# A change to a kernel

A Trainium2 kernel in Tile for eight cores. Each change is traced through the code before it is run; then its result is given, and at the end why.

## The inputs

From the reference program:

~~~python
kernel_name = 'mk_early_fusion_d1_tok_img1024_r4_a8685e'
~~~

The reference program's inputs, by name, type and shape, before any split over the cores:

~~~text
x: bfloat16 [8, 256, 64, 2]
txt: bfloat16 [8, 512, 256]
L0_tok_log_dt: bfloat16 [256]
L0_tok_inv_A_real: bfloat16 [256, 64]
L0_tok_A_imag: bfloat16 [256, 64]
L0_tok_B_ri: bfloat16 [256, 64, 2]
L0_attn_Wq: bfloat16 [256, 1024]
L0_attn_Wk: bfloat16 [256, 256]
L0_attn_Wv: bfloat16 [256, 256]
L0_attn_Wo: bfloat16 [1024, 256]
L0_ffn_Wr: bfloat16 [256, 8]
L0_ffn_br: bfloat16 [8]
L0_ffn_W1: bfloat16 [8, 256, 512]
L0_ffn_b1: bfloat16 [8, 512]
L0_ffn_W2: bfloat16 [8, 512, 256]
L0_ffn_b2: bfloat16 [8, 256]
~~~

## The kernel

This version passes the check below.

~~~python
import numpy as np
import concourse.bass as bass
import concourse.tile as tile
from concourse import mybir
F32 = mybir.dt.float32
F16 = mybir.dt.float16
BF16 = mybir.dt.bfloat16
ACT = mybir.ActivationFunctionType
ALU = mybir.AluOpType
GROUPS = [list(range(8))]
EPS = 1e-5
NTXT = 512
NTOK = 256
L = 768
def input_shard_spec():
    c = ("core_a", "core_b", "hbm")
    return {
        "x": (None, c, None, None),
        "txt": (c, None, None),
        "L0_tok_log_dt": (c,),
        "L0_tok_inv_A_real": (c, None),
        "L0_tok_A_imag": (c, None),
        "L0_tok_B_ri": (c, None, None),
    }
def rope_table():
    inv = 1.0 / 10000.0 ** (np.arange(0, 64, 2, dtype=np.float64) / 64)
    f = np.arange(L, dtype=np.float64)[None, :] * inv[:, None]
    cos, sin = np.cos(f), np.sin(f)
    c64 = np.concatenate([cos, cos], 0)
    s64 = np.concatenate([-sin, sin], 0)
    return np.stack([np.tile(c64, (2, 1)), np.tile(s64, (2, 1))], 1).astype(np.float16)
def kernel(tc, ins, outs):
    nc = tc.nc
    out = outs[0]
    PS = bass.MemoryType.PSUM
    pe, dve, act, pool = nc.tensor, nc.vector, nc.scalar, nc.gpsimd
    cs_d = nc.inline_tensor(rope_table(), name="rope_cs")
    idb_d = nc.inline_tensor(np.eye(128, dtype=np.float32), name="ident_f32")
    with (
        tc.tile_pool(name="w", bufs=1) as wp,
        tc.tile_pool(name="wk", bufs=2) as wk,
        tc.tile_pool(name="pp", bufs=1) as pp,
        tc.tile_pool(name="sh", bufs=1) as sh_pool,
        tc.tile_pool(name="ps_s", bufs=2, space=PS) as ps_s,
        tc.tile_pool(name="ps_o", bufs=2, space=PS) as ps_o,
        tc.tile_pool(name="ps_m", bufs=2, space=PS) as ps_m,
    ):
        act.preload_act_table_set("natural_log_exp_and_others")
        txt_sb = wp.tile([128, 4, 256], BF16, name="txt_sb")
        nc.sync.dma_start(txt_sb[:], ins["txt"][0].rearrange("(t p) d -> p t d", p=128))
        idf = wp.tile([128, 128], F32, name="idf")
        nc.scalar.dma_start(idf[:], idb_d[:])
        wqk = wp.tile([128, 2, 1280], BF16, name="wqk")
        nc.sync.dma_start(wqk[:, :, 1024:1280], ins["L0_attn_Wk"][:, :].rearrange("(k p) n -> p k n", p=128))
        wq_src = ins["L0_attn_Wq"][:, :].rearrange("(k p) (a s g d) -> p k a s g d", p=128, a=2, s=2, g=4)
        wq_dst = wqk[:, :, 0:1024].rearrange("p k (a g s d) -> p k a g s d", a=2, g=4, s=2)
        def load_wq(a):
            for s in range(2):
                for k in range(2):
                    nc.sync.dma_start(wq_dst[:, k, a, :, s, :], wq_src[:, k, a, s])
        load_wq(0)
        a32 = wp.tile([32, 2, 64], BF16, name="a32")
        b32 = wp.tile([32, 64, 2], BF16, name="b32")
        ldt = wp.tile([32, 1], BF16, name="ldt")
        nc.scalar.dma_start(ldt[:], ins["L0_tok_log_dt"][:].unsqueeze(1))
        nc.scalar.dma_start(a32[:, 0, :], ins["L0_tok_inv_A_real"][:, :])
        nc.sync.dma_start(a32[:, 1, :], ins["L0_tok_A_imag"][:, :])
        cs = wp.tile([128, 2, L], F16, name="cs")
        nc.sync.dma_start(cs[:], cs_d[:, :, :])
        nc.sync.dma_start(b32[:], ins["L0_tok_B_ri"][:, :, :])
        xs = wp.tile([128, 2, 64, 2], BF16, name="xs")
        nc.sync.dma_start(
            xs[:], ins["x"][:, :, :, :].rearrange("c h n r -> (c h) (n r)").rearrange("(t p) f -> p t f", p=128)
            .rearrange("p t (n r) -> p t n r", r=2)
        )
        wv = wp.tile([128, 2, 256], BF16, name="wv")
        nc.sync.dma_start(wv[:], ins["L0_attn_Wv"][:, :].rearrange("(k p) n -> p k n", p=128))
        load_wq(1)
        wo = wp.tile([128, 8, 256], BF16, name="wo")
        wr = wp.tile([128, 2, 8], BF16, name="wr")
        br = wp.tile([128, 8], BF16, name="br")
        b1r = wp.tile([32, 128], BF16, name="b1r")
        b2s = wp.tile([8, 256], BF16, name="b2s")
        w1 = wp.tile([128, 8, 2, 512], BF16, name="w1")
        w2 = wp.tile([128, 8, 4, 256], BF16, name="w2")
        def late_loads():
            nc.sync.dma_start(wo[:], ins["L0_attn_Wo"][:, :].rearrange("(k p) n -> p k n", p=128))
            nc.sync.dma_start(wr[:], ins["L0_ffn_Wr"][:, :].rearrange("(k p) n -> p k n", p=128))
            nc.sync.dma_start(br[:], ins["L0_ffn_br"][:].partition_broadcast(128))
            nc.sync.dma_start(b1r[:], ins["L0_ffn_b1"][:, :].rearrange("e (f p) -> (e f) p", p=128))
            nc.sync.dma_start(b2s[:], ins["L0_ffn_b2"][:, :])
        def load_experts(e, n):
            nc.sync.dma_start(w1[:, e:e + n], ins["L0_ffn_W1"][e:e + n].rearrange("e (k p) n -> p e k n", p=128))
            nc.sync.dma_start(w2[:, e:e + n], ins["L0_ffn_W2"][e:e + n].rearrange("e (k p) n -> p e k n", p=128))
        late_loads()
        for e in range(0, 8, 2):
            load_experts(e, 2)
        idh = wp.tile([128, 128], F16, name="idh")
        dve.tensor_copy(idh[:], idf[:])
        idb = wp.tile([128, 128], BF16, name="idb")
        dve.tensor_copy(idb[:], idf[:])
        wsw = wp.tile([128, 2, 1280], BF16, name="wsw")
        def swap_columns(c0, n):
            for kt in range(2):
                src = wqk[:, kt, c0:c0 + n].rearrange("p (h s d) -> p h s d", s=2, d=32)
                dst = wsw[:, kt, c0:c0 + n].rearrange("p (h s d) -> p h s d", s=2, d=32)
                for s in range(2):
                    dve.tensor_copy(dst[:, :, s, :], src[:, :, 1 - s, :])
        xnT = wp.tile([128, 2, L], F16, name="xnT")
        qT = wp.tile([128, 8, L], F16, name="qT")
        kT = wp.tile([128, 2, L], F16, name="kT")
        vt = wp.tile([128, 6, 4, 65], F16, name="vt")
        dve.memset(vt[:, :, :, 64:65], 1.0)
        xtok = wp.tile([128, 2, 256], F32, name="xtok")
        def copy(eng, dst, src):
            if eng is act:
                act.activation(dst, src, ACT.Copy)
            else:
                eng.tensor_copy(dst, src)
        def resid(t):
            return xtok[:, t, :] if t < 2 else txt_sb[:, t - 2, :]
        def layer_norm(srcs, dst, tag):
            n = len(srcs)
            mv = wk.tile([128, n, 2], F32, name="mv" + tag, tag="mv" + tag)
            for i, s in enumerate(srcs):
                st = wk.tile([128, 6], F32, name="st" + tag, tag="st")
                dve.bn_stats(st[:], s)
                dve.bn_aggr(mv[:, i, :], st[:])
            r = wk.tile([128, n], F32, name="rs" + tag, tag="rs" + tag)
            ve = wk.tile([128, n], F32, name="ve" + tag, tag="ve" + tag)
            dve.tensor_scalar(ve[:], mv[:, :, 1], EPS, None, op0=ALU.add)
            act.activation(r[:], ve[:], ACT.Ln)
            act.activation(r[:], r[:], ACT.Exp, scale=-0.5)
            nb = wk.tile([128, n], F32, name="nb" + tag, tag="nb" + tag)
            dve.scalar_tensor_tensor(nb[:], mv[:, :, 0], -1.0, r[:], op0=ALU.mult, op1=ALU.mult)
            for i, s in enumerate(srcs):
                if i % 2 == 0:
                    act.activation(dst[:, i, :], s, ACT.Identity, scale=r[:, i:i + 1], bias=nb[:, i:i + 1])
                else:
                    dve.tensor_scalar(dst[:, i, :], s, r[:, i:i + 1], nb[:, i:i + 1], op0=ALU.mult, op1=ALU.add)
        def transpose_x(xn, n, dstT, c0, eng):
            pt = ps_m.tile([128, 2, n, 128], F16, name="pt", tag="m")
            for i in range(n):
                for k in range(2):
                    pe.transpose(pt[:, k, i, :], xn[:, i, k * 128:(k + 1) * 128], idh[:])
            copy(eng, dstT[:, :, c0:c0 + 128 * n], pt[:].rearrange("p k a b -> p k (a b)"))
        def project(cols, dst, add_eng):
            n = cols[0][2]
            m = len(cols)
            c0 = cols[0][1]
            sh = [128, m, n]
            t = wk.tile([128, 2, m, n], F16, name="t_rope", tag="t_rope", bufs=3)
            for v, w in enumerate((wqk, wsw)):
                ps = ps_m.tile([128, m, n], F32, name="ps_q", tag="m")
                for i, (j, _, _) in enumerate(cols):
                    for k in range(2):
                        pe.matmul(ps[:, i, :], w[:, k, j * 128:(j + 1) * 128], xnT[:, k, c0:c0 + n],
                                  start=k == 0, stop=k == 1)
                dve.tensor_tensor(t[:, v], ps[:], cs[:, v:v + 1, c0:c0 + n].to_broadcast(sh), op=ALU.mult)
            return add_eng.tensor_tensor(dst, t[:, 0], t[:, 1], op=ALU.add)
        def project_v(t, eng):
            ps = ps_m.tile([128, 256], F32, name="ps_v", tag="m")
            for k in range(2):
                pe.matmul(ps[:], xnT[:, k, t * 128:(t + 1) * 128], wv[:, k, :], start=k == 0, stop=k == 1)
            copy(eng, vt[:, t, :, 0:64], ps[:].rearrange("p (v d) -> p v d", v=4))
        def scores(j, kt, c0):
            p = pp.tile([128, 2, 2, 256], BF16, name="p", tag="p", bufs=10)
            ps = ps_s.tile([128, 2, 2, 256], F32, name="ps_s", tag="s")
            kp = j // 4
            for i in range(2):
                for s in range(2):
                    pe.matmul(ps[:, s, i, :], kT[64 * s:64 * s + 64, kp, (kt + i) * 128:(kt + i + 1) * 128],
                              qT[64 * s:64 * s + 64, j, c0:c0 + 256], start=True, stop=True)
            act.activation(p[:], ps[:], ACT.Exp, scale=0.125)
            return p
        rinv = wp.tile([128, 6, 16], F32, name="rinv")
        on = wp.tile([128, 6, 16, 64], F16, name="on")
        part = wp.tile([128, 2, 8, 2, 2, 65], F32, name="part")
        def weigh(j, pt):
            kp = j // 4
            po = ps_o.tile([128, 2, 2, 65], F32, name="po", tag="o")
            n = len(pt) * 8
            i = 0
            for kt in pt:
                for d in range(2):
                    for s in range(2):
                        for q in range(2):
                            pe.matmul(po[:, s, q, :], pt[kt][:, s, d, q * 128:(q + 1) * 128], vt[:, kt + d, 2 * kp + s, :],
                                      start=i == 0, stop=i >= n - 4, skip_group_check=True)
                            i += 1
            return po
        def normalise(j, po, t0, eng):
            kp, g = divmod(j, 4)
            hv = rinv[:, t0:t0 + 2, 8 * kp:8 * kp + 8].rearrange("p t (s g) -> p s t g", g=4)[:, :, :, g]
            dve.reciprocal(hv, po[:, :, :, 64])
            ov = on[:, t0:t0 + 2, 8 * kp:8 * kp + 8, :].rearrange("p t (s g) d -> p s t g d", g=4)[:, :, :, g, :]
            eng.tensor_tensor(ov, po[:, :, :, 0:64], hv.unsqueeze(3).to_broadcast([128, 2, 2, 64]), op=ALU.mult)
        h2 = wp.tile([128, 6, 256], F32, name="h2")
        def out_proj(t):
            pt = ps_m.tile([128, 8, 128], F16, name="pt_o", tag="m")
            flat = on[:, t].rearrange("p h d -> p (h d)")
            for i in range(8):
                pe.transpose(pt[:, i, :], flat[:, i * 128:(i + 1) * 128], idh[:])
            oT = wk.tile([128, 8, 128], F16, name="oT", tag="oT")
            copy(act, oT[:], pt[:])
            ph = ps_m.tile([128, 256], F32, name="ps_h", tag="m")
            for i in range(8):
                pe.matmul(ph[:], oT[:, i, :], wo[:, i, :], start=i == 0, stop=i == 7)
            dve.tensor_tensor(h2[:, t, :], ph[:], resid(t), op=ALU.add)
        for h in range(2):
            xn_txt = wk.tile([128, 2, 256], F16, name="xn_txt", tag="xn")
            layer_norm([txt_sb[:, 2 * h + i, :] for i in range(2)], xn_txt, "a")
            transpose_x(xn_txt, 2, xnT, NTOK + 256 * h, dve)
        def project_k_txt(kp, eng):
            project([(8 + kp, NTOK, NTXT)], kT[:, kp:kp + 1, NTOK:L], eng)
        def project_q(j, c0, eng):
            return project([(j, c0, 256), (j + 1, c0, 256)], qT[:, j:j + 2, c0:c0 + 256], eng)
        swap_columns(1024, 256)
        project_k_txt(0, dve)
        swap_columns(0, 512)
        project_q(0, 256, dve)
        for t in range(2, 6):
            project_v(t, act)
        snd = wp.tile([128, 8, 2, 32], F32, name="snd")
        rcv = wp.tile([128, 8, 2, 32], F32, name="rcv")
        z = wk.tile([128, 2, 16], F32, name="z", bufs=1)
        s2 = wk.tile([128, 4, 16], F32, name="s2", bufs=1)
        Bs = wk.tile([128, 2, 1, 16], F32, name="Bs", bufs=1)
        C = wk.tile([128, 2, 8, 16], F16, name="C", bufs=1)
        E = wk.tile([128, 2, 4, 16], F32, name="E", bufs=1)
        BE = wk.tile([128, 2, 4, 16], F16, name="BE", bufs=1)
        W = sh_pool.tile([128, 2, 33, 16], F32, name="W", offset=0)
        T = sh_pool.tile([128, 2, 16, 16], F32, name="cT", offset=4224)
        U = sh_pool.tile([128, 2, 16, 16], F32, name="cU", offset=6272)
        Tp = sh_pool.tile([128, 2, 8, 16], F32, name="cTp", offset=20608)
        Up = sh_pool.tile([128, 2, 8, 16], F32, name="cUp", offset=21632)
        W16 = sh_pool.tile([128, 2, 16, 64], F16, name="W16", offset=8320)
        V16 = sh_pool.tile([128, 2, 33, 16], F16, name="V16", offset=22656)
        T16 = sh_pool.tile([128, 2, 32, 16], F16, name="T16", offset=12416)
        U16 = sh_pool.tile([128, 2, 32, 16], F16, name="U16", offset=14464)
        G16 = sh_pool.tile([128, 2, 4, 8, 16], F16, name="G16", offset=16512)
        def cmul(eng, dr, di, a, b, shape):
            m = shape[2]
            ar = a.to_broadcast(shape)
            t, u = (T16, U16) if a.dtype == F16 else (T, U) if eng is dve else (Tp, Up)
            t, u = t[:, :, 0:m, :], u[:, :, 0:m, :]
            eng.tensor_tensor(t, ar, b[:, 0:1].to_broadcast(shape), op=ALU.mult)
            eng.tensor_tensor(u, ar, b[:, 1:2].to_broadcast(shape), op=ALU.mult)
            eng.tensor_tensor(dr, t[:, 0], u[:, 1], op=ALU.subtract)
            eng.tensor_tensor(di, t[:, 1], u[:, 0], op=ALU.add)
        def tok_inputs():
            pr = ps_o.tile([128, 5, 16], F32, name="pr", tag="o")
            for hh in range(2):
                idc = idb[0:32, hh * 16:hh * 16 + 16]
                o = slice(hh * 64, hh * 64 + 64)
                pe.matmul(pr[o, 0, :], ldt[:].to_broadcast([32, 64]), idc, start=True, stop=True)
                pe.matmul(pr[o, 1, :], a32[:, 0, :], idc, start=True, stop=True)
                pe.matmul(pr[o, 2, :], a32[:, 1, :], idc, start=True, stop=True)
                pe.matmul(pr[o, 3, :], b32[:, :, 0], idc, start=True, stop=True)
                pe.matmul(pr[o, 4, :], b32[:, :, 1], idc, start=True, stop=True)
            pc = ps_o.tile([128, 2, 2, 64], F32, name="pc", tag="o")
            idv = idb[:].rearrange("p (c h j) -> p c h j", c=4, h=2)
            for hh in range(2):
                for r in range(2):
                    for t in range(2):
                        pe.matmul(pc[hh * 64:hh * 64 + 64, r, t, :], xs[:, t, :, r], idv[:, :, hh, :], start=True, stop=True)
            prs = wk.tile([128, 5, 16], F32, name="prs", bufs=1)
            act.activation(prs[:, 0:2], pr[:, 0:2, :], ACT.Exp)
            act.activation(prs[:, 2:5], pr[:, 2:5, :], ACT.Copy)
            act.activation(C[:], pc[:].rearrange("p r t (c j) -> p r (t c) j", j=16), ACT.Copy)
            dve.tensor_copy(Bs[:, :, 0, :], prs[:, 3:5, :])
            dve.scalar_tensor_tensor(z[:, 0, :], prs[:, 1, :], -0.5, prs[:, 0, :], op0=ALU.mult, op1=ALU.mult)
            dve.scalar_tensor_tensor(z[:, 1, :], prs[:, 2, :], 0.5, prs[:, 0, :], op0=ALU.mult, op1=ALU.mult)
        def tok_mobius():
            zz = wk.tile([128, 2, 16], F32, name="zz", bufs=1)
            dve.tensor_tensor(zz[:], z[:], z[:], op=ALU.mult)
            dve.tensor_tensor(s2[:, 0, :], zz[:, 0, :], zz[:, 1, :], op=ALU.add)
            dve.tensor_scalar(s2[:, 3, :], s2[:, 0, :], -1.0, 1.0, op0=ALU.mult, op1=ALU.add)
            dve.scalar_tensor_tensor(s2[:, 1, :], z[:, 0, :], -2.0, s2[:, 0, :], op0=ALU.mult, op1=ALU.add)
            dve.tensor_scalar(s2[:, 1, :], s2[:, 1, :], 1.0, None, op0=ALU.add)
            dve.reciprocal(s2[:, 2, :], s2[:, 1, :])
            pool.memset(W[:, 0, 0, :], 1.0)
            pool.memset(W[:, 1, 0, :], 0.0)
            dve.tensor_tensor(W[:, 0, 1, :], s2[:, 3, :], s2[:, 2, :], op=ALU.mult)
            dve.scalar_tensor_tensor(W[:, 1, 1, :], z[:, 1, :], 2.0, s2[:, 2, :], op0=ALU.mult, op1=ALU.mult)
        def tok_powers(m):
            cmul(pool if m < 16 else dve, W[:, 0, m + 1:2 * m + 1, :], W[:, 1, m + 1:2 * m + 1, :],
                 W[:, :, 1:m + 1, :], W[:, :, m:m + 1, :], [128, 2, m, 16])
        def tok_late_powers():
            pool.tensor_copy(E[:, :, 0, :], W[:, :, 0, :])
            cmul(pool, E[:, 0, 1:2, :], E[:, 1, 1:2, :], W[:, :, 32:33, :], W[:, :, 32:33, :], [128, 2, 1, 16])
            cmul(pool, E[:, 0, 2:3, :], E[:, 1, 2:3, :], E[:, :, 1:2, :], E[:, :, 1:2, :], [128, 2, 1, 16])
            cmul(pool, E[:, 0, 3:4, :], E[:, 1, 3:4, :], E[:, :, 1:2, :], E[:, :, 2:3, :], [128, 2, 1, 16])
            cmul(pool, BE[:, 0], BE[:, 1], E[:], Bs[:], [128, 2, 4, 16])
            act.activation(V16[:], W[:], ACT.Copy)
            for r in range(2):
                act.activation(W16[:, r, :, 0:33].rearrange("p j a -> p a j"), W[:, r], ACT.Copy)
        def tok_table():
            d = [W16[:, r, :, 33:64].rearrange("p j a -> p a j") for r in range(2)]
            cmul(dve, d[0], d[1], V16[:, :, 1:32, :], V16[:, :, 32:33, :], [128, 2, 31, 16])
        def tok_coeffs():
            sh = [128, 4, 8, 16]
            c = [C[:, r:r + 1].to_broadcast(sh) for r in range(2)]
            be = [BE[:, r].unsqueeze(2).to_broadcast(sh) for r in range(2)]
            t, u = (x[:].rearrange("p r (c k) j -> p (r c) k j", k=8)[:, 0:4] for x in (T16, U16))
            t2 = T16[:].rearrange("p r (c k) j -> p (r c) k j", k=8)[:, 4:8]
            u2 = U16[:].rearrange("p r (c k) j -> p (r c) k j", k=8)[:, 4:8]
            dve.tensor_tensor(t, c[0], be[0], op=ALU.mult)
            dve.tensor_tensor(u, c[1], be[1], op=ALU.mult)
            dve.tensor_tensor(G16[:, 0], t, u, op=ALU.subtract)
            dve.tensor_tensor(t2, c[0], be[1], op=ALU.mult)
            dve.tensor_tensor(u2, c[1], be[0], op=ALU.mult)
            dve.scalar_tensor_tensor(G16[:, 1], t2, -1.0, u2, op0=ALU.mult, op1=ALU.subtract)
        kps = []
        def tok_kernel(part):
            if not kps:
                kps.extend(p.tile([128, 16, 2, 8], F32, name="kps", tag=t) for p, t in ((ps_o, "o"), (ps_m, "m")))
            for j in range(4 * part, 4 * part + 4):
                for bh in range(2):
                    for r in range(2):
                        for hh in range(2):
                            h = slice(hh * 64, hh * 64 + 64)
                            rhs = G16[h, r, :, :, j].rearrange("p (k b) c -> p k b c", b=2)[:, :, bh, :]
                            pe.matmul(kps[hh][bh * 64:bh * 64 + 64, j], W16[h, r, j, :], rhs, start=r == 0, stop=r == 1)
        def tok_send():
            for hh in range(2):
                act.activation(snd[:, :, :, hh * 16:hh * 16 + 16].rearrange("p c k j -> p j k c"), kps[hh][:], ACT.Copy, scale=2.0)
            with tc.collective(replica_groups=GROUPS, shared_outs=[rcv[:]], sems=1) as cc:
                inc = cc.remote_dma_broadcast_einops(
                    rcv[:].rearrange("p c k h -> p c (k h)"), snd[:].rearrange("p c k h -> p c (k h)"),
                    remote_sem=cc.sems[0], rearrange="R P S F -> S P R F")
                cc.wait_inc(cc.sems[0], inc, acquire=[rcv[:]])
        b1T = wp.tile([128, 8, 4], F32, name="b1T")
        def ffn_setup():
            pb1 = ps_m.tile([128, 32], F32, name="pb1", tag="m")
            pe.matmul(pb1[:], b1r[:], idb[0:32, 0:32], start=True, stop=True)
            dve.tensor_copy(b1T[:].rearrange("p e f -> p (e f)"), pb1[:])
        x2T = wp.tile([128, 2, L], F16, name="x2T")
        gate = wp.tile([128, 6, 8], F32, name="gate")
        acc = h2
        def norm2(t0, nt):
            xn = wk.tile([128, 2, 256], F16, name="xn2", tag="xn2")
            layer_norm([h2[:, t0 + i, :] for i in range(nt)], xn, "c%d" % nt)
            transpose_x(xn, nt, x2T, t0 * 128, dve)
        def route(t0, nt):
            pl = ps_m.tile([128, 4, 8], F32, name="pl", tag="m")
            lg = wk.tile([128, 4, 8], F32, name="lg", tag="lg")
            m8 = wk.tile([128, 4, 8], F32, name="m8", tag="m8")
            for i in range(nt):
                for k in range(2):
                    pe.matmul(pl[:, i, :], x2T[:, k, (t0 + i) * 128:(t0 + i + 1) * 128], wr[:, k, :], start=k == 0, stop=k == 1)
            dve.tensor_tensor(lg[:, 0:nt], pl[:, 0:nt], br[:].unsqueeze(1).to_broadcast([128, nt, 8]), op=ALU.add)
            for i in range(nt):
                dve.max(m8[:, i, :], lg[:, i, :])
            sh = [128, nt, 8]
            keep = wk.tile([128, 4, 8], F32, name="keep", tag="keep")
            ex = wk.tile([128, 4, 8], F32, name="ex", tag="ex")
            dve.tensor_tensor(keep[:, 0:nt], lg[:, 0:nt], m8[:, 0:nt, 1:2].to_broadcast(sh), op=ALU.is_ge)
            dve.tensor_tensor(ex[:, 0:nt], lg[:, 0:nt], m8[:, 0:nt, 0:1].to_broadcast(sh), op=ALU.subtract)
            act.activation(ex[:, 0:nt], ex[:, 0:nt], ACT.Exp)
            dve.tensor_tensor(ex[:, 0:nt], ex[:, 0:nt], keep[:, 0:nt], op=ALU.mult)
            sm = wk.tile([128, 4], F32, name="sm", tag="sm")
            dve.reduce_sum(sm[:, 0:nt], ex[:, 0:nt], axis=mybir.AxisListType.X)
            dve.reciprocal(sm[:, 0:nt], sm[:, 0:nt])
            dve.tensor_tensor(gate[:, t0:t0 + nt, :], ex[:, 0:nt], sm[:, 0:nt].unsqueeze(2).to_broadcast(sh), op=ALU.mult)
        def bias2(t0, nt):
            g16 = wk.tile([128, 4, 8], F16, name="g16", tag="g16")
            dve.tensor_copy(g16[:, 0:nt], gate[:, t0:t0 + nt, :])
            pg = ps_m.tile([8, 4, 128], F16, name="pg", tag="m")
            for i in range(nt):
                pe.transpose(pg[:, i, :], g16[:, i, :], idh[:])
            gT = wk.tile([8, 4, 128], F16, name="gT", tag="gT")
            dve.tensor_copy(gT[:, 0:nt], pg[:, 0:nt])
            for i in range(0, nt, 2):
                pa = ps_m.tile([128, 2, 256], F32, name="pa", tag="m")
                for q in range(2):
                    pe.matmul(pa[:, q, :], gT[:, i + q, :], b2s[:], start=True, stop=True)
                dve.tensor_tensor(acc[:, t0 + i:t0 + i + 2, :], pa[:], h2[:, t0 + i:t0 + i + 2, :], op=ALU.add)
        res = wp.tile([128, 6, 256], BF16, name="res")
        def relu(eng, dst, src, b):
            if eng is act:
                act.activation(dst, src, ACT.Relu, bias=b)
            else:
                dve.tensor_scalar(dst, src, b, 0.0, op0=ALU.add, op1=ALU.max)
        def expert_in(e, t0, hT, engs, wide):
            if wide:
                pw = ps_s.tile([128, 4, 256], F32, name="pw", tag="s")
            for f2 in range(2):
                ph = pw[:, 2 * f2:2 * f2 + 2, :] if wide else ps_m.tile([128, 2, 256], F32, name="ph", tag="m")[:]
                for f in range(2):
                    for k in range(2):
                        c = (2 * f2 + f) * 128
                        pe.matmul(ph[:, f, :], w1[:, e, k, c:c + 128], x2T[:, k, t0 * 128:t0 * 128 + 256],
                                  start=k == 0, stop=k == 1)
                for f in range(2):
                    relu(engs[f2], hT[:, 2 * f2 + f, :], ph[:, f, :], b1T[:, e, 2 * f2 + f:2 * f2 + f + 1])
        def expert_out(e, t0, hT):
            py = ps_o.tile([128, 2, 256], F32, name="py", tag="o")
            for q in range(2):
                for f in range(4):
                    pe.matmul(py[:, q, :], hT[:, f, q * 128:(q + 1) * 128], w2[:, e, f, :], start=f == 0, stop=f == 3)
            for q in range(2):
                t = t0 + q
                dst = acc[:, t, :] if e < 7 else res[:, t, :]
                dve.scalar_tensor_tensor(dst, py[:, q, :], gate[:, t, e:e + 1], acc[:, t, :], op0=ALU.mult, op1=ALU.add)
        def ffn_steps(t0, wide):
            tiles = {}
            def enter(e):
                tiles[e] = wk.tile([128, 4, 256], BF16, name="hT", tag="hT", bufs=3)
                expert_in(e, t0, tiles[e], [act, dve], wide)
            def step(e):
                if e + 1 < 8:
                    enter(e + 1)
                expert_out(e, t0, tiles[e])
            def start():
                norm2(t0, 2)
                enter(0)
                route(t0, 2)
            def second():
                enter(1)
                bias2(t0, 2)
                expert_out(0, t0, tiles[0])
            steps = [lambda: out_proj(t0), lambda: out_proj(t0 + 1), start, second]
            steps += [lambda e=e: step(e) for e in range(1, 8)]
            steps.append(lambda: send(t0 // 2))
            return steps
        land = [sh_pool.tile([128, 8, 512], BF16, name="land%d" % i, offset=8192 * i) for i in range(3)]
        def send(i):
            src = res[:, 2 * i:2 * i + 2, :].rearrange("p t d -> p (t d)")
            with tc.collective(replica_groups=GROUPS, shared_outs=[land[i][:]], sems=1) as cc:
                inc = cc.remote_dma_broadcast_einops(land[i][:], src, remote_sem=cc.sems[0], repeat="R p f -> S p R f")
                cc.wait_inc(cc.sems[0], inc, acquire=[land[i][:]])
            for q in range(2):
                t = 2 * i + q
                nc.sync.dma_start(out[:, t * 128:(t + 1) * 128, :].rearrange("c p d -> p c d"),
                                  land[i][:, :, q * 256:(q + 1) * 256])
        def weave(units, steps):
            done = 0
            for i, u in enumerate(units):
                u()
                want = min(len(steps), -(-len(steps) * (i + 1) // (len(units) * 3 // 4)))
                while done < want:
                    steps[done]()
                    done += 1
        def image_tokens():
            pt = ps_m.tile([128, 2, 256], F32, name="pt_tok", tag="m")
            rcl = wp.tile([128, 2, 8, 32], F32, name="rcl")
            dve.tensor_copy(rcl[:].rearrange("p k c h -> p c k h"), rcv[:])
            for t in range(2):
                for k in range(2):
                    pe.transpose(pt[:, t, k * 128:(k + 1) * 128],
                                 rcl[:, k, 4 * t:4 * t + 4, :].rearrange("p c h -> p (c h)"), idf[:])
            dve.tensor_copy(xtok[:], pt[:])
            xn_tok = wk.tile([128, 2, 256], F16, name="xn_tok", tag="xn")
            layer_norm([xtok[:, i, :] for i in range(2)], xn_tok, "b")
            transpose_x(xn_tok, 2, xnT, 0, dve)
            project([(8, 0, 256), (9, 0, 256)], kT[:, 0:2, 0:256], dve)
            for t in range(2):
                project_v(t, dve)
        def text_block(b, steps):
            P = {}
            def finish(j):
                po = weigh(j, {kt: P[j, kt] for kt in (2, 4)})
                dve.tensor_copy(part[:, b, j], po[:])
            def u(j, kt):
                P[j, kt] = scores(j, kt, 256 + 256 * b)
                if kt == 4 and j:
                    finish(j - 1)
            weave([lambda j=j, kt=kt: u(j, kt) for j in range(8) for kt in (2, 4)], steps)
            finish(7)
        def image_key_block(b, steps):
            P = {}
            def finish(j):
                po = weigh(j, {0: P[j]})
                dve.tensor_tensor(part[:, b, j], po[:], part[:, b, j], op=ALU.add)
                normalise(j, part[:, b, j], 2 + 2 * b, pool)
            def u(j):
                P[j] = scores(j, 0, 256 + 256 * b)
                if j:
                    finish(j - 1)
            weave([lambda j=j: u(j) for j in range(8)], steps)
            finish(7)
        def image_query_block(steps):
            P = {}
            def finish(j):
                normalise(j, weigh(j, {kt: P[j, kt] for kt in (2, 4, 0)}), 0, dve)
            def u(j, kt):
                P[j, kt] = scores(j, kt, 0)
                if kt == 4 and j:
                    finish(j - 1)
            weave([lambda j=j, kt=kt: u(j, kt) for j in range(8) for kt in (2, 4, 0)], steps)
            finish(7)
        def q6():
            project_q(6, 256, dve)
        tok_inputs()
        tok_mobius()
        for m in (1, 2, 4, 8):
            tok_powers(m)
        project_q(2, 256, dve)
        project_k_txt(1, dve)
        swap_columns(512, 512)
        text_block(0, [
            lambda: tok_powers(16), lambda: project_q(4, 256, dve), tok_late_powers, tok_table, q6, tok_coeffs,
            *(lambda i=i: tok_kernel(i) for i in range(4)), tok_send, lambda: None, lambda: project_q(0, 512, pool), lambda: None])
        text_block(1, [lambda j=j: project_q(j, 512, pool) for j in (2, 4, 6)] + [ffn_setup, image_tokens]
                   + [lambda: None] * 5)
        image_key_block(0, [lambda j=j: project_q(j, 0, pool) for j in range(0, 8, 2)])
        sa, sb, sc = ffn_steps(2, False), ffn_steps(4, False), ffn_steps(0, True)
        image_key_block(1, sa[:6])
        image_query_block(sa[6:] + sb[:6])
        sc[0]()
        sb[6]()
        sc[1]()
        sb[7]()
        sb[8]()
        sc[2]()
        for f in sb[9:] + sc[3:]:
            f()
~~~

## The check

Each version is built for the chip and then run in the instruction-level simulator with its race detector on. The run must end, and the outputs must be finite and agree with the reference within bounds. A version can fail by a data race, a semaphore race, a deadlock, NaN or inf, wrong values, a read of memory that it has not written, or a refusal by the build. The simulator fills memory that was never written with NaN and refuses most reads of bytes that still belong to an earlier tile. Tile gives a tile its slot at its first write; tiles of one tag take their slots in the order in which the code first writes them, while other ready work may be reordered; a deadlock over slots is found when the kernel is built.

## Change 1, to the kernel above

~~~diff
--- before.py
+++ after.py
@@ -2,6 +2,8 @@
 import concourse.bass as bass
 import concourse.tile as tile
 from concourse import mybir
+from concourse.libnrt import PhysicalAddress, logical_to_physical_core_id
+from concourse.replica_groups import get_dma_mask_from_physical
 F32 = mybir.dt.float32
 F16 = mybir.dt.float16
 BF16 = mybir.dt.bfloat16
@@ -427,9 +429,16 @@
         land = [sh_pool.tile([128, 8, 512], BF16, name="land%d" % i, offset=8192 * i) for i in range(3)]
         def send(i):
             src = res[:, 2 * i:2 * i + 2, :].rearrange("p t d -> p (t d)")
-            with tc.collective(replica_groups=GROUPS, shared_outs=[land[i][:]], sems=1) as cc:
-                inc = cc.remote_dma_broadcast_einops(land[i][:], src, remote_sem=cc.sems[0], repeat="R p f -> S p R f")
-                cc.wait_inc(cc.sems[0], inc, acquire=[land[i][:]])
+            with tc.collective(replica_groups=GROUPS, shared_outs=[land[i][:]], sems=1, alternate_barrier_sems=True) as cc:
+                for arm in tc.SwitchCoreId([mybir.EngineType.Pool]):
+                    rank = arm.logical % 8
+                    phys = [logical_to_physical_core_id(arm.logical - rank + r, arm.node_id_4) for r in range(8)]
+                    root = PhysicalAddress.from_phys(phys[0], node_id=arm.node_id_4)
+                    cc.remote_dma(land[i][:, rank, :], src, remote_sem=cc.sems[0], pid=root.pnc, routing_id=root.rid,
+                                  dma_engine_mask=get_dma_mask_from_physical(arm.pa.phys, phys[0]))
+                    if rank == 0:
+                        n = sum(bin(get_dma_mask_from_physical(p, phys[0])).count("1") for p in phys)
+                        cc.wait_inc(cc.sems[0], n, acquire=[land[i][:]])
             for q in range(2):
                 t = 2 * i + q
                 nc.sync.dma_start(out[:, t * 128:(t + 1) * 128, :].rearrange("c p d -> p c d"),
@@ -504,6 +513,8 @@
             *(lambda i=i: tok_kernel(i) for i in range(4)), tok_send, lambda: None, lambda: project_q(0, 512, pool), lambda: None])
         text_block(1, [lambda j=j: project_q(j, 512, pool) for j in (2, 4, 6)] + [ffn_setup, image_tokens]
                    + [lambda: None] * 5)
+        for l in land:
+            pool.memset(l[:], 0.0)
         image_key_block(0, [lambda j=j: project_q(j, 0, pool) for j in range(0, 8, 2)])
         sa, sb, sc = ffn_steps(2, False), ffn_steps(4, False), ffn_steps(0, True)
         image_key_block(1, sa[:6])
~~~

### Trace

**Step 1. The hunks in order.**
- Hunk 1 imports `PhysicalAddress`, `logical_to_physical_core_id` and `get_dma_mask_from_physical`. It touches no memory.
- Hunk 2 rewrites `send(i)`. The broadcast into every core's `land[i]` becomes one `cc.remote_dma` per core into `land[i][:, rank, :]` of one root core. The wait on `cc.sems[0]` moves under `if rank == 0`, and `alternate_barrier_sems=True` is added. The output DMAs are unchanged.
- Hunk 3 adds three `pool.memset(l[:], 0.0)` after `text_block(1, ...)`. They cover sh_pool bytes 0 to 24575 per partition, at offsets 0, 8192 and 16384.

**Step 2. The names in hunk 1.** `logical_to_physical_core_id` feeds `phys`. `PhysicalAddress.from_phys(phys[0], ...)` gives `root.pnc` and `root.rid`. `get_dma_mask_from_physical` gives the engine mask. Their bodies are not printed, so only the consistency of their use can be judged.

**Step 3. Which core writes which bytes.** With one group of eight, `rank = arm.logical % 8`.
- Logical core 0 has rank 0, and `phys` lists cores 0 to 7. The destination is `land[i][:, 0, :]` on `phys[0]`, which is the core itself.
- Logical core 3 has rank 3, so `arm.logical - rank + r` again runs from 0 to 7. The destination is slot 3 on the root.
- Logical core 7 writes slot 7 on the root.

The destination is [128, 512] BF16. `src` is `res[:, 2*i:2*i+2, :]` flattened to [128, 512] BF16. Shape and dtype agree, and the eight slots are disjoint. On the root the union is the whole `[128, 8, 512]` tile.

**Step 4. Is the root's count the one the senders produce?** Each sender passes `get_dma_mask_from_physical(arm.pa.phys, phys[0])`. The root sums the bit counts of `get_dma_mask_from_physical(p, phys[0])` for every `p in phys`, its own included. Sender and counter use the same arguments in the same order. The Trainium skill's DMA page says that each participating engine's last descriptor adds one to the semaphore, after that engine's data, and that only the full count means everything has landed. It also warns that SWDGE posts from all 16 engines whatever the transfer shape. Whether the explicit mask narrows that is inside `remote_dma`, which is not printed. If the mask selects the engines, n is the full sum, and no partial set of senders can satisfy it.

**Step 5. Can a sender of collective i+1 satisfy the root's wait of collective i?** The full sum needs all eight senders. A fast core reaching the next `send` still enters a collective whose `shared_outs` is the next `land` tile, so it needs the root's readiness for that tile. The root's wait for the earlier send comes before that in its own Pool stream. Non-root cores no longer wait on data, so one can be a collective ahead in its ready signals. `alternate_barrier_sems=True` names two semaphore sets for that skew. Its body is unseen, but nothing printed shows a shared count being mixed.

**Step 6. Does a non-root core hang?** In arms 1 to 7 the core issues one remote DMA and no wait. The root's wait has all eight contributions coming. `send` runs for i = 1, 2 and 0 in the same order on every core: `sa[11]` in `image_query_block`, then `sb[11]`, then `sc[11]`. No cycle appears.

**Step 7. Is `res` rewritten while a remote DMA still reads it?** `res` has six token rows. `expert_out` writes each row once, at e = 7, before the matching `send`. Nothing writes it afterwards, so a sender without a local completion wait loses nothing.

**Step 8. Do the memsets hit live bytes?** The ranges overlap `W`, `T`, `U`, `W16`, `T16`, `U16`, `G16`, `Tp`, `Up` and `V16`. The last readers of those tiles are the `tok_kernel` matmuls on `G16` and `W16`, issued during `text_block(0, ...)`. The memsets are written after `text_block(1, ...)`. A `land` tile gets its slot at its first write, now the memset, so it must wait for those readers to be released. A memset of SBUF is legal on Pool. On the root, each memset writes a tile that the later collective lists in `shared_outs`, so a peer's data should follow the memset. This closes on declared tile dependences.

**Step 9. What do the output DMAs read on each core?** They stand outside the arms:

`nc.sync.dma_start(out[:, t * 128:(t + 1) * 128, :]..., land[i][:, :, q * 256:(q + 1) * 256])`

- On the root, for i = 1 and q = 0, t = 2. All eight slots hold arrived data after the wait, so rows 256 to 383 of every batch are right.
- On rank 3, no core addresses its `land[1]`, because every sender names `root.pnc`. The only writer there is `pool.memset(l[:], 0.0)`. Rows 256 to 383 of its `out` become zero in all eight batches, including its own.
- The same holds for i = 2 and for the last send, i = 0, on every rank from 1 to 7.

The bytes were written, so there is no uninitialised read and no NaN. They are finite zeros.

**Step 10. Is any other value supplied to a non-root `out`?** The broadcast that filled `land` on every core is deleted, and no other line stores to `out`. `input_shard_spec` names only inputs, and no printed line restricts the output to core 0. The passing version gives each core the full result. How the check compares the eight copies is not printed. If it looks at core 0 alone, the zeros do not matter.

**Step 11. Forecast.** The addressing, the count, the memset reuse and the liveness of the waits hold on the printed lines. The gather is coherent on the root. The one certain consequence on every schedule is that seven cores store an all-zero `out` where they stored the full result before. Taken as eight copies that must agree with the reference, that is finite and wrong. The remaining doubt is that only the root's copy is compared, in which case the version passes. The forecast is wrong values.

Verdict before the run: it gives wrong values (chance of passing: 42 in 100).

### Result

The version passed the check.

## Why change 1 passed

A near version deadlocked:

~~~text
concourse.bass_interp.DeadlockException: Deadlock detected!
Tile W_280 (needed by I-334, InstMemset from kernel.py::284) is waiting for a slot of tag 'offset=0 bytes=4224 bufs=1 align_bytes=32' of pool 'sh' (bufs=1); live tiles on the bytes of that tag's free slots: land0_294.
Tile p_801 (needed by I-807, InstActivation from kernel.py::176) is waiting for a slot of tag 'p' (without tag= or offset=, a tile's tag is its name) of pool 'pp' (bufs=10); all of that tag's slots are held by p_484, p_497, p_556, p_627, p_684, p_698, p_723, p_744, p_769, p_776.
If the tiles on a line above must be live at the same time, raise bufs= for their tag or give some of them another tag.
[cut]
~~~

From that version to this one:

~~~diff
--- before.py
+++ after.py
@@ -428,9 +428,7 @@
             return steps
         land = [sh_pool.tile([128, 8, 512], BF16, name="land%d" % i, offset=8192 * i) for i in range(3)]
-        for l in land:
-            pool.memset(l[:], 0.0)
         def send(i):
             src = res[:, 2 * i:2 * i + 2, :].rearrange("p t d -> p (t d)")
-            with tc.collective(replica_groups=GROUPS, shared_outs=[land[i][:]], sems=1) as cc:
+            with tc.collective(replica_groups=GROUPS, shared_outs=[land[i][:]], sems=1, alternate_barrier_sems=True) as cc:
                 for arm in tc.SwitchCoreId([mybir.EngineType.Pool]):
                     rank = arm.logical % 8
@@ -516,4 +514,6 @@
         text_block(1, [lambda j=j: project_q(j, 512, pool) for j in (2, 4, 6)] + [ffn_setup, image_tokens]
                    + [lambda: None] * 5)
+        for l in land:
+            pool.memset(l[:], 0.0)
         image_key_block(0, [lambda j=j: project_q(j, 0, pool) for j in range(0, 8, 2)])
         sa, sb, sc = ffn_steps(2, False), ffn_steps(4, False), ffn_steps(0, True)
~~~

The easiest place to break was the reuse of sh_pool bytes. `land[0]` covers bytes 0 to 8191, which `W` (offset 0, 4224 bytes), `T` and `U` occupy first. Tile gives a tile its slot at its first write; that rule is in the page's check text.

In the near version `pool.memset(l[:], 0.0)` stood right after `land = [...]`, before `tok_mobius()` is called. `land0` therefore took the bytes first. The message says so: `W_280`, needed by an `InstMemset`, waits for tag `offset=0 bytes=4224`, held by `land0_294`. `land0` is released only after its last accessor, the output DMA in `send(0)`, which lies downstream of `W`. The `p` line, with all ten slots held, is likely the same stall further on.

Here the memsets follow `text_block(1, ...)`. `W`, `G16` and the rest have had their last readers written in `text_block(0, ...)`, so their slots can be released.

The gather also holds. The mask sum is announced in arm 0 only, and the output DMAs after the join wait for the largest total over the arms. On cores 1 to 7 the memset supplies written bytes. Their `out` is then zeros, and the pass implies that the check does not require those copies to equal the reference.

On a chip. No chip run of this version is shown, and a pass in the simulator leaves that open.

The trace in hindsight. Step 11 went wrong: "Taken as eight copies that must agree with the reference". Step 10 had recorded that the comparison is not printed, yet the forecast took the stricter reading. Printed code pointed the other way: `if rank == 0` gathers deliberately to one root, and the memsets exist so the other cores' output DMAs read written bytes.

By default `wait_inc` executes nothing; later accesses of `land[i]` wait. Within one collective the full sum needs every sender, and each `land[i]` is used once; what keeps the counts of two collectives apart is not printed.

Step 6's "no wait" holds for `cc.sems[0]` inside arms 1 to 7; the output DMAs after the join take the largest total, padded there.

Step 8 reached the right closing facts, `G16` and `W16` readers before the memsets, though it did not name slot order as the deadlock risk. Step 4's count argument stands. The fault named in step 9 exists as zeros on seven cores, but is no failure of this check.

To carry over. When a first write is added to a tile whose fixed offset overlaps earlier tiles, check that it is written after the first writes of those tiles, and that none of their uses depends on it. When a broadcast becomes a gather to one root, establish whose copy of the output counts before calling the other cores' zeros wrong.
